# A change to a kernel

A Trainium2 kernel in raw Bass. Each change is traced through the code before it is run; then its result is given, and at the end why.

## The inputs

From the reference program:

~~~python
kernel_name = 'mk_seq_preln_d1_jaxref_r8_d4a0fb'
~~~

The reference program's inputs, by name, type and shape:

~~~text
L0_attn_x: float32 [2, 1024, 128]
L0_attn_Wq: float32 [512, 128]
L0_attn_Wk: float32 [512, 128]
L0_attn_Wv: float32 [1024, 128]
L0_attn_Wg: float32 [1024, 128]
L0_attn_Wo: float32 [128, 1024]
L0_attn_gn_weight: float32 [1024]
L0_attn_gn_bias: float32 [1024]
L0_ffn_centroids: float32 [8, 128]
L0_ffn_ln_g: float32 [8, 128]
L0_ffn_ln_b: float32 [8, 128]
L0_ffn_W1: float32 [8, 128, 512]
L0_ffn_b1: float32 [8, 512]
L0_ffn_W2: float32 [8, 512, 128]
L0_ffn_b2: float32 [8, 128]
~~~

## The kernel

This version passes the check below. Parts that the changes do not touch are left out, as marked.

~~~python
from contextlib import ExitStack
import numpy as np
import concourse.bass as bass
from concourse import mybir
F32 = mybir.dt.float32
F32R = mybir.dt.float32r
I32 = mybir.dt.int32
U32 = mybir.dt.uint32
ALU = mybir.AluOpType
ACT = mybir.ActivationFunctionType
AX = mybir.AxisListType
ds = bass.ds
P = 128
B, T, HID = 2, 1024, 128
H, D, V = 8, 64, 128
NC = T // P
HP = H // 2
E, F = 8, 512
FC = F // P
EPS = 1e-5
NTOK = B * T
NT = NTOK // P
SLOTS = NT + E - 1
SLOTW = 24
QT = NT
RING = 4
LEAD = RING + 1
LAG = LEAD + 1
_at = 0
def _col(n):
    global _at
    _at += n
    return slice(_at - n, _at)
C_ID = _col(P)
C_COS = _col(NC * D)
C_SIN = _col(NC * D)
C_GV = _col(H)
C_EPS = _col(H)
C_GCV = _col(HP * V)
C_MASK = _col(H * P)
C_PART = _col(1)
C_PAD = _col(1)
C_TRI = _col(P)
C_IOTA = _col(P)
C_SLOT = _col(SLOTW)
C_FIRST = _col(E)
C_STEP = _col(NT)
C_TOK = _col(NT)
C_ONES = _col(P)
C_ALL = _at
# ... lines 51 to 79 left out
def preln_retention_moe_kernel(nc, x_in, wqkvg_in, wo_in, gn_in, cen_in, lng_in, lnb_in,
                               w1_in, b1_in, w2_in, b2_in, const_in, out):
    ctx = ExitStack()
    with ctx:
        def sb(name, shape, dt=F32):
            return ctx.enter_context(nc.sbuf_tensor(name, shape, dt))
        def sem(name):
            return ctx.enter_context(nc.semaphore(name))
        payload = nc.dram_tensor("payload", (NTOK, 2 * HID), F32, kind="Internal").ap()
# ... lines 89 to 98 left out
        w1 = sb("w1", [P, E * F])
        w2 = sb("w2", [P, E, FC, HID])
        b2_rep = sb("b2_rep", [P, E * HID])
        b1 = sb("b1", [P, E * FC])
        xn = sb("xn", [P, B, HID])
        xT_hi = sb("xT_hi", [P, B, P], F32R)
# ... lines 105 to 132 left out
        bankA, bankB, bankC, bankD = [ctx.enter_context(nc.psum_tensor(f"bank{c}", [P, 512], F32)) for c in "ABCD"]
        ring = [bankA, bankD, bankB, bankC]
        bankU = [[ctx.enter_context(nc.psum_tensor(f"bankU{b}{par}", [P, 512], F32)) for par in range(2)] for b in range(B)]
        route = sb("route", [P, 128])
        best, first, rank, tile_f, row_f = [route[:, 2 * k:2 * k + 2] for k in range(5)]
        eq, chosen, before, placed = [route[:, 16 + 16 * k:32 + 16 * k].rearrange("p (b e) -> p b e", b=B) for k in range(4)]
# ... lines 139 to 155 left out
        erow = sgf[:, 0:1024].rearrange("p (r n) -> p r n", r=RING)
        eout = sgf[:, 1024:1536].rearrange("p (r n) -> p r n", r=RING)
        resid = sgf[:, 1536:2048].rearrange("p (r n) -> p r n", r=RING)
        exT = sgf[:, 2048:2048 + 2 * P].rearrange("p (a t) -> p a t", a=2)
        hidT = sgf[:, 2560:3584].rearrange("p (a c t) -> p a c t", a=2, c=FC)
        w1_cur = sb("w1_cur", [P, 2, F])
        w2_cur = sb("w2_cur", [P, RING, F])
        b1_cur = sb("b1_cur", [P, RING, FC])
        ident = cst[:, C_ID]
        cos_t = cst[:, C_COS].rearrange("p (n d) -> p n d", d=D)
        sin_t = cst[:, C_SIN].rearrange("p (n d) -> p n d", d=D)
        mask_t = cst[:, C_MASK].rearrange("p (a n) -> p a n", a=2)
        x_in_sem = [sem(f"x_in_sem{i}") for i in range(2)]
        id_in = sem("id_in")
        c_in = [sem(f"c_in{i}") for i in range(2)]
        w_in = [sem(f"w_in{i}") for i in range(3)]
        small_in = sem("small_in")
        wo_in_sem = sem("wo_in_sem")
        w1_in_sem = sem("w1_in_sem")
        w2_in_sem = sem("w2_in_sem")
        b_in = [sem("b1_in_sem"), sem("b2_in_sem")]
        w_hi_done, w_lo_done = sem("w_hi_done"), sem("w_lo_done")
        x_var, x_rstd, x_nb = sem("x_var"), sem("x_rstd"), sem("x_nb")
        xn_done = sem("xn_done")
        xT_mm, xT_hi_done, xT_lo_done = sem("xT_mm"), sem("xT_hi_done"), sem("xT_lo_done")
        g_mm, sg_done = sem("g_mm"), sem("sg_done")
        qk_mm, rot_mul, rot_add = sem("qk_mm"), sem("rot_mul"), sem("rot_add")
        v_mm, v_done = sem("v_mm"), sem("v_done")
        qkT_mm, qkT_done = sem("qkT_mm"), sem("qkT_done")
        sc_mm, sc_done = sem("sc_mm"), sem("sc_done")
        u_mm, u_var, u_rstd, z_done = sem("u_mm"), sem("u_var"), sem("u_rstd"), sem("z_done")
        kg_done, decayed, st_mm, st_done = sem("kg_done"), sem("decayed"), sem("st_mm"), sem("st_done")
        zT_mm, za_done, y_done, y_dve = sem("zT_mm"), sem("za_done"), sem("y_done"), sem("y_dve")
        wo_mm, x2_done = sem("wo_mm"), sem("x2_done")
        z_var, z_rstd, z_nb, z2_done, rn_done, rs_done = (sem(n) for n in ("z_var", "z_rstd", "z_nb", "z2_done", "rn_done", "rs_done"))
        z2T_mm, z2T_done, lg_mm, lg_done = sem("z2T_mm"), sem("z2T_done"), sem("lg_mm"), sem("lg_done")
        pay_out = sem("pay_out")
        dve = sem("dve_chain")
        pool_init, pool_chain = sem("pool_init"), sem("pool_chain")
        chosen_done, rank_mm, rank_read, one_done, ids_mm, ids_add = (
            sem(n) for n in ("chosen_done", "rank_mm", "rank_read", "one_done", "ids_mm", "ids_add"))
        columns_done, plan_done, table_done = sem("columns_done"), sem("plan_done"), sem("table_done")
        row_placed = sem("row_placed")
        e_in = [sem(f"e_in{i}") for i in range(RING)]
        e_out = [sem(f"e_out{i}") for i in range(RING)]
        totals_mm, slots_mm = sem("totals_mm"), sem("slots_mm")
        ezT_mm, exT_done, w1_done, w2_done, h_mm, hid_done = (
            sem(n) for n in ("ezT_mm", "exT_done", "w1_done", "w2_done", "h_mm", "hid_done"))
        y_mm, eo_done, resid_done = (sem(n) for n in ("y_mm", "eo_done", "resid_done"))
        block = ctx.enter_context(nc.Block())
        @block.sync
        def _(sp):
            x_rows = x_in.rearrange("b (n p) d -> p b n d", p=P)
            for b in range(B):
                sp.dma_start(x_all[:, b, 0:2, :], x_rows[:, b, 0:2, :]).then_inc(x_in_sem[0], 16)
            sp.dma_start(cst[:, C_ID], const_in[:, C_ID]).then_inc(id_in, 16)
            for i in range(3):
                sp.dma_start(w_raw[:, 1024 * i:1024 * i + 1024], wqkvg_in[:, 1024 * i:1024 * i + 1024]).then_inc(w_in[i], 16)
            sp.dma_start(cst[:, P:C_GCV.start], const_in[:, P:C_GCV.start]).then_inc(c_in[0], 16)
            for b in range(B):
                sp.dma_start(x_all[:, b, 2:NC, :], x_rows[:, b, 2:NC, :]).then_inc(x_in_sem[1], 16)
            sp.dma_start(cst[:, C_GCV.start:C_ALL], const_in[:, C_GCV.start:C_ALL]).then_inc(c_in[1], 16)
            sp.dma_start(gn[:, :, :], gn_in).then_inc(small_in, 16)
            sp.dma_start(cen[:, :], cen_in).then_inc(small_in, 16)
            sp.dma_start(lng[:, :], lng_in).then_inc(small_in, 16)
            sp.dma_start(lnb[:, :], lnb_in).then_inc(small_in, 16)
            sp.dma_start(wo[:, :, :], wo_in).then_inc(wo_in_sem, 16)
            sp.dma_start(w1[:, :], w1_in).then_inc(w1_in_sem, 16)
            sp.dma_start(w2[:, :, :, :], w2_in).then_inc(w2_in_sem, 16)
            sp.dma_start(b1[:, :], b1_in).then_inc(b_in[0], 16)
            sp.dma_start(b2_rep[:, :], b2_in.partition_broadcast(P)).then_inc(b_in[1], 16)
            def store_rows(n):
                sp.wait_ge(rn_done, n)
                sp.wait_ge(rs_done, n)
                sp.dma_start(payload.rearrange("(b n p) c -> p b n c", b=B, p=P)[:, :, ds(n - 1, 1), :]
                             .rearrange("p b a c -> p b (a c)"), rows[:, :, :]).then_inc(pay_out, 16)
            with sp.Fori(1, NC + 1) as n:
                store_rows(n)
        @block.gpsimd
        def _(pool):
            chain = {"base": 0, "n": 0}
            def link(ins):
                chain["n"] += 1
                ins.then_inc(pool_chain, 1)
                pool.wait_ge(pool_chain, chain["base"] + chain["n"])
            pool.memset(half_row[:, :], -0.5).then_inc(pool_init, 1)
            pool.memset(zero_u[:, :], 0).then_inc(pool_init, 1)
            pool.memset(table[:, :, :], 0).then_inc(pool_init, 1)
            pool.wait_ge(pool_init, 3)
            def rstd(out_ap, in_ap):
                return pool.tensor_tensor(out_ap, in_ap, half_row[:, 0:in_ap.shape[1]], ALU.pow)
            def rstd_heads(n, b):
                pool.wait_ge(u_var, 2 * n + b + 1)
                link(rstd(rs_u[:, b, :], ve_u[:, b, :]))
                pool.tensor_tensor(nb_u[:, b, :], mean_u[:, b, :], rs_u[:, b, :], ALU.mult).then_inc(u_rstd, 1)
            def decay_state(n, b):
                pool.wait_ge(u_mm, 2 * n + b + 1)
                pool.tensor_tensor(state[:, b, :], state[:, b, :], cst[:, C_GCV], ALU.mult).then_inc(decayed, 1)
            def rotate(n, i):
                pool.wait_ge(rot_mul, 4 * n + i + 1)
                pool.tensor_tensor(rot[:, i, :], rot[:, i, :], rot_sin[:, i % 2, :], ALU.add).then_inc(rot_add, 1)
            def gate(n, j):
                pool.wait_ge(za_done, 4 * n + j + 1)
                y = yT[:, 2 * j:2 * j + 2, :].rearrange("p h n -> p (h n)")
                pool.tensor_tensor(y, y, sg[:, ds(n % 2, 1), 2 * j:2 * j + 2, :].rearrange("p a h n -> p (a h n)"),
                                   ALU.mult).then_inc(y_done, 1)
            def weigh_keys(n, b):
                pool.wait_ge(rot_add, 4 * n + 2 * b + 2)
                pool.tensor_tensor(kg[:, b, :].rearrange("p (h d) -> p h d", h=H),
                                   rot[:, 2 * b + 1, :].rearrange("p (h d) -> p h d", h=H),
                                   cst[:, C_GV].unsqueeze(2).broadcast_to([P, H, D]), ALU.mult).then_inc(kg_done, 1)
            def step(n, prev2, prev, cur, next1, next2):
# ... lines 268 to 278 left out
                if cur:
                    rstd_heads(n, 0)
                    if prev and next1:
                        decay_state(n, 0)
                        decay_state(n, 1)
# ... lines 284 to 300 left out
            def rstd_x(i, c):
                pool.wait_ge(x_var, i + 1)
                link(rstd(rs_x[:, c], ve_x[:, c]))
                pool.tensor_tensor(nb_x[:, c], mean_x[:, c], rs_x[:, c], ALU.mult).then_inc(x_nb, 1)
# ... lines 305 to 323 left out
            def place(t, slot):
                pool.tensor_tensor(at[:, slot, :], table[:, ds(t, 1), :].rearrange("p a w -> p (a w)"), zero_u[:, :],
                                   ALU.add).then_inc(row_placed, 1)
            def gather(j, slot):
                pool.indirect_dma_start(out=erow[:, j, :], out_offset=None, in_=payload,
                                        in_offset=bass.IndirectOffsetOnAxis(ap=at[:, slot, 1:2], axis=0),
                                        bounds_check=last_token, oob_is_err=False).then_inc(e_in[j], 16)
            def scatter(j):
                pool.indirect_dma_start(out=out.rearrange("b t d -> (b t) d"), in_=eout[:, j, :], in_offset=None,
                                        out_offset=bass.IndirectOffsetOnAxis(ap=at[:, (j + 1) % RING, 0:1], axis=0),
                                        bounds_check=last_token, oob_is_err=False).then_inc(e_out[j], 16)
            def tile(k, j, turn, has_prev2, has_gather):
                if has_gather:
                    pool.wait_ge(resid_done, k + 1)
                    pool.wait_ge(ezT_mm, k + 2)
                if has_prev2:
                    pool.wait_ge(eo_done, k - 1)
                if not (isinstance(turn, int) and turn == 0):
                    if j > 0:
                        pool.wait_ge(e_out[j - 1], 16 * turn)
                    if j == RING - 1:
                        pool.wait_ge(e_out[j], 16 * turn)
                pool.wait_ge(row_placed, k + LEAD)
                place(k + LEAD, j)
                if has_gather:
                    gather(j, (j - 1) % RING)
                if has_prev2:
                    scatter((j - 2) % RING)
# ... lines 352 to 360 left out
            for j in range(RING):
                tile(j, j, 0, j > 1, True)
            with pool.Fori(1, (SLOTS - 7) // RING) as m:
                for j in range(RING):
                    tile(m * RING + j, j, m, True, True)
            for k in range(SLOTS - 7, SLOTS):
                tile(k, k % RING, k // RING, True, k + 4 < SLOTS)
            pool.wait_ge(eo_done, SLOTS - 1)
            pool.wait_ge(e_out[(SLOTS - 5) % RING], 16 * len(range((SLOTS - 5) % RING, SLOTS - 4, RING)))
            pool.wait_ge(row_placed, SLOTS + LEAD)
            place(SLOTS + LEAD, SLOTS % RING)
            scatter((SLOTS - 2) % RING)
            pool.wait_ge(eo_done, SLOTS)
            pool.wait_ge(row_placed, SLOTS + LEAD + 1)
            scatter((SLOTS - 1) % RING)
            for j in range(RING):
                pool.wait_ge(e_out[j], 16 * len(range(j, SLOTS, RING)))
        @block.scalar
        def _(act):
            def normalise_x(n):
                if isinstance(n, int) and n == 0:
                    act.wait_ge(x_nb, 1)
                else:
                    act.wait_ge(xT_mm, n)
                for b in range(B):
                    a = act.activation(xn[:, b, :], x_all[:, b, ds(n, 1), :].rearrange("p a d -> p (a d)"), ACT.Identity,
                                       scale=rs_x[:, ds(n * B + b, 1)], bias=nb_x[:, ds(n * B + b, 1)])
                a.then_inc(xn_done, 1)
            def x_high(n):
                act.wait_ge(xT_mm, n + 1)
                act.activation(xT_hi[:, :, :].rearrange("p b t -> p (b t)"), bankU[0][1][:, 0:B * P], ACT.Copy).then_inc(xT_hi_done, 1)
            def normalise_heads(n, b):
                act.wait_ge(u_rstd, 2 * n + b + 1)
                for h in range(H):
                    a = act.activation(z[:, b, h * V:(h + 1) * V], bankU[b][h % 2][:, (h // 2) * V:(h // 2 + 1) * V], ACT.Identity,
                                       scale=rs_u[:, b, h:h + 1], bias=nb_u[:, b, h:h + 1])
                a.then_inc(z_done, 1)
            def open_gate(n, prev2):
                for j in range(4):
                    act.wait_ge(g_mm, 4 * n + j + 1)
                    if prev2:
                        act.wait_ge(y_done, 4 * n - 7 + j)
                    act.activation(sg[:, ds(n % 2, 1), 2 * j:2 * j + 2, :].rearrange("p a h n -> p (a h n)"),
                                   ring[j][:, :], ACT.Silu).then_inc(sg_done, 1)
            def weigh_heads(n, j):
                act.wait_ge(zT_mm, 4 * n + 1 + j)
                for h in (2 * j, 2 * j + 1):
                    a = act.activation(yT[:, h, :], bankU[j // 2][j % 2][:, (h % 2) * 256:(h % 2) * 256 + 256], ACT.Identity,
                                       scale=gn[:, 0, h:h + 1], bias=gn[:, 1, h:h + 1])
                a.then_inc(za_done, 1)
            def copy_z2(n, bank):
                act.wait_ge(z2T_mm, n + 1)
                act.activation(z2T[:, :, :].rearrange("p b t -> p (b t)"), bank[:, 0:B * P], ACT.Copy).then_inc(z2T_done, 1)
            def copy_logits(n, bank):
                act.wait_ge(lg_mm, n + 1)
                act.activation(logit[:, :, :].rearrange("p b e -> p (b e)"), bank[:, 256:256 + B * E], ACT.Copy).then_inc(lg_done, 1)
            def copy_v(n):
                for i in range(4):
                    act.wait_ge(v_mm, 4 * n + i + 1)
                    act.activation(v_sb[:, i // 2, 512 * (i % 2):512 * (i % 2) + 512], ring[i][:, :], ACT.Copy).then_inc(v_done, 1)
            def copy_qk(n):
                for i in range(4):
                    act.wait_ge(qkT_mm, 4 * n + i + 1)
                    act.activation(qkT[:, i, :], ring[i][:, :], ACT.Copy).then_inc(qkT_done, 1)
            def step(n, prev2, prev, cur, next1, next2):
                if prev:
                    for j in range(4):
                        weigh_heads(n - 1, j)
                        if j == 1 and not cur:
                            copy_logits(n - 2, bankB)
                if next1:
# ... lines 432 to 436 left out
                if next1:
                    copy_v(n + 1)
                if prev and next1:
                    copy_z2(n - 1, bankU[0][0])
                if next2:
                    x_high(n + 2)
                if next1:
                    copy_qk(n + 1)
                if prev and next1:
                    copy_logits(n - 1, bankU[0][0])
                if cur:
                    normalise_heads(n, 1)
                if not next1:
                    copy_z2(n - 1, bankB)
                if not cur:
                    copy_logits(n - 1, bankB)
            for i in range(3):
                act.wait_ge(w_in[i], 16)
                act.activation(w_hi[:, 1024 * i:1024 * i + 1024], w_raw[:, 1024 * i:1024 * i + 1024], ACT.Copy).then_inc(w_hi_done, 1)
                if i == 0:
                    normalise_x(0)
                elif i == 1:
                    x_high(0)
            normalise_x(1)
            open_gate(0, False)
            copy_v(0)
            x_high(1)
            copy_qk(0)
            act.wait_ge(x_nb, 2)
            act.wait_ge(small_in, 64)
            step(0, False, False, True, True, True)
            step(1, False, True, True, True, True)
            with act.Fori(2, NC - 2) as n:
                step(n, True, True, True, True, True)
            step(NC - 2, True, True, True, True, False)
            step(NC - 1, True, True, True, False, False)
            step(NC, True, True, False, False, False)
            act.wait_ge(plan_done, 1)
            for w in (w1_in_sem, w2_in_sem, b_in[0]):
                act.wait_ge(w, 16)
            def fetch_weights(k, j):
                e = act.value_load(expert_i[0:1, ds(k, 1)], min_val=0, max_val=E - 1)
                act.activation(w1_cur[:, j % 2, :], w1[:, ds(e * F, F)], ACT.Copy)
                act.activation(b1_cur[:, j, :], b1[:, ds(e * FC, FC)], ACT.Copy).then_inc(w1_done, 1)
                act.activation(w2_cur[:, j, :], w2[:, :, :, :].rearrange("p e c d -> p (e c d)")[:, ds(e * F, F)],
                               ACT.Copy).then_inc(w2_done, 1)
            def tile(k, j, has_prev2):
                if has_prev2:
                    act.wait_ge(y_mm, k - 1)
                act.wait_ge(h_mm, k + 1)
                fetch_weights(k + 2, (j + 2) % RING)
            fetch_weights(0, 0)
            fetch_weights(1, 1)
            for j in range(RING):
                tile(j, j, j >= 2)
            with act.Fori(1, (SLOTS - 3) // RING) as m:
                for j in range(RING):
                    tile(m * RING + j, j, True)
            tile(SLOTS - 3, 0, True)
        @block.tensor
        def _(pe):
            def split3(out_ap, l_hi, l_lo, r_hi, r_lo):
                pe.matmul(out_ap, l_hi, r_hi, start=True, stop=False)
                pe.matmul(out_ap, l_hi, r_lo, start=False, stop=False)
                return pe.matmul(out_ap, l_lo, r_hi, start=False, stop=True)
            def x_turn(n):
                pe.wait_ge(xn_done, n + 1)
                for b in range(B):
                    mm = pe.transpose(bankU[0][1][:, b * P:(b + 1) * P], xn[:, b, :], ident)
                mm.then_inc(xT_mm, 1)
            def project_qk(n, free, values):
                pe.wait_ge(xT_lo_done, n + 1)
                for i in range(4):
                    pe.wait_ge(free, values[i])
                    s = slice(1024 + 512 * (i % 2), 1536 + 512 * (i % 2))
                    split3(ring[i][:, :], xT_hi[:, i // 2, :], xT_lo[:, i // 2, :], w_hi[:, s], w_lo[:, s]).then_inc(qk_mm, 1)
            def project_g(n, prev3):
                pe.wait_ge(xT_lo_done, n + 1)
                for j in range(4):
                    if not (isinstance(n, int) and n == 0):
                        pe.wait_ge(rot_mul, 4 * n + j + 1)
                        if j == 0 and prev3:
                            pe.wait_ge(rank_read, n - 2)
                    for c in (2 * j, 2 * j + 1):
                        s = slice(c * P, (c + 1) * P)
                        mm = split3(ring[j][:, (c % 2) * 256:(c % 2) * 256 + 256], w_hi[:, s], w_lo[:, s],
                                    xT_hi[:, :, :].rearrange("p b t -> p (b t)"), xT_lo[:, :, :].rearrange("p b t -> p (b t)"))
                    mm.then_inc(g_mm, 1)
            def project_v(n, prev3, prev2, prev):
                for i in range(4):
                    if not prev:
                        pe.wait_ge(rot_mul, 4 * n + i + 1)
                    elif i == 0:
                        if prev2:
                            pe.wait_ge(x2_done, n - 1)
                        else:
                            pe.wait_ge(sg_done, 4 * n + 1)
                    elif i >= 2:
                        pe.wait_ge(st_done, 2 * n - 3 + i)
                    elif prev3:
                        pe.wait_ge(ids_add, n - 2)
                    else:
                        pe.wait_ge(sg_done, 4 * n + 2)
                    s = slice(2048 + 512 * (i % 2), 2560 + 512 * (i % 2))
                    split3(ring[i][:, :], xT_hi[:, i // 2, :], xT_lo[:, i // 2, :], w_hi[:, s], w_lo[:, s]).then_inc(v_mm, 1)
            def turn_z(n, logits_read, has_x):
                pe.wait_ge(z_done, 2 * n + 2)
                for j in range(4):
                    if j == 0 and logits_read is not None:
                        pe.wait_ge(lg_done, logits_read)
                    if j == 1 and has_x:
                        pe.wait_ge(xT_lo_done, n + 3)
                    for h in (2 * j, 2 * j + 1):
                        for b in range(B):
                            c = (h % 2) * 256 + b * P
                            mm = pe.transpose(bankU[j // 2][j % 2][:, c:c + P], z[:, b, h * V:(h + 1) * V], ident)
                    mm.then_inc(zT_mm, 1)
            def turn_qk(n):
                for i in range(4):
                    pe.wait_ge(rot_add, 4 * n + i + 1)
                    pe.wait_ge(v_done, 4 * n + i + 1)
                    for p in range(HP):
                        mm = pe.transpose(ring[i][:, p * P:(p + 1) * P], rot[:, i, p * P:(p + 1) * P], ident)
                    mm.then_inc(qkT_mm, 1)
            def rank_tokens(n, bank):
                pe.wait_ge(chosen_done, n + 1)
                o = bank[:, 0:B * E]
                pe.matmul(o, cst[:, C_TRI], chosen.rearrange("p b e -> p (b e)"), start=True, stop=False)
                pe.matmul(o, cst[:, C_ONES], before.rearrange("p b e -> p (b e)"), start=False, stop=True).then_inc(rank_mm, 1)
            def spread_tokens(n):
                pe.wait_ge(one_done, n + 1)
                for b in range(B):
                    mm = pe.matmul(bankD[:, 0:P], one_tile[:, b, :, :].rearrange("p e q -> p (e q)"), one_row[:, b, :],
                                   start=(b == 0), stop=(b == B - 1))
                mm.then_inc(ids_mm, 1)
            def scores(n, b):
                pe.wait_ge(qkT_done, 4 * n + 2 * b + 2)
                for h in range(H):
                    par, p = h % 2, h // 2
                    q = qkT[par * D:(par + 1) * D, 2 * b, p * P:(p + 1) * P]
                    k = qkT[par * D:(par + 1) * D, 2 * b + 1, p * P:(p + 1) * P]
                    mm = pe.matmul(ring[2 * b + par][:, p * P:(p + 1) * P], k, q, start=True, stop=True)
                    if h >= H - 2:
                        mm.then_inc(sc_mm, 1)
            def project_out_pair(n, j):
                if j % 2 == 0:
                    pe.wait_ge(y_done, 4 * n + j // 2 + 1)
                else:
                    pe.wait_ge(y_dve, j // 2 + 1)
                for h in (2 * j, 2 * j + 1):
                    for b in range(B):
                        mm = pe.matmul([bankC, bankU[0][0]][b][:, 0:HID], yT[:, h, b * P:(b + 1) * P], wo[:, h, :],
                                       start=(h == 0), stop=(h == H - 1))
                return mm
            def project_out(n):
                pe.wait_ge(y_done, 4 * n + 4)
                for b in range(B):
                    for h in range(H):
                        mm = pe.matmul(bankA[:, b * HID:(b + 1) * HID], yT[:, h, b * P:(b + 1) * P], wo[:, h, :],
                                       start=(h == 0), stop=(h == H - 1))
                mm.then_inc(wo_mm, 1)
            def retain(n, b, prev):
# ... lines 599 to 602 left out
                for p in range(HP):
                    if prev:
                        for par in range(2):
                            hs = slice(par * D, (par + 1) * D)
                            pe.matmul(bankU[b][par][:, p * V:(p + 1) * V], qkT[hs, 2 * b, p * P:(p + 1) * P],
                                      state[hs, b, p * V:(p + 1) * V], start=True, stop=False)
                    for par in range(2):
                        h = 2 * p + par
                        mm = pe.matmul(bankU[b][par][:, p * V:(p + 1) * V], prob[:, b, par, p * P:(p + 1) * P],
                                       v_sb[:, b, h * V:(h + 1) * V], start=not prev, stop=True)
                mm.then_inc(u_mm, 1)
            def update_state(n, b):
                pe.wait_ge(kg_done, 2 * n + b + 1)
                pe.wait_ge(sg_done, 4 * n + 7 + b)
                for h in range(H):
                    par, p = h % 2, h // 2
                    mm = pe.matmul([bankB, bankC][b][par * D:(par + 1) * D, p * V:(p + 1) * V],
                                   kg[:, b, h * D:(h + 1) * D], v_sb[:, b, h * V:(h + 1) * V], start=True, stop=True)
                mm.then_inc(st_mm, 1)
            def turn_z2(n, bank):
                pe.wait_ge(z2_done, n + 1)
                for b in range(B):
                    mm = pe.transpose(bank[:, b * P:(b + 1) * P], z2[:, b, :], ident)
                mm.then_inc(z2T_mm, 1)
            def logits(n, bank):
                pe.wait_ge(z2T_done, n + 1)
                for b in range(B):
                    mm = pe.matmul(bank[:, 256 + b * E:256 + (b + 1) * E], z2T[:, b, :], cen[:, :], start=True, stop=True)
                mm.then_inc(lg_mm, 1)
            def step(n, prev2, prev, cur, next1, next2):
# ... lines 633 to 635 left out
                if prev:
                    turn_z(n - 1, (n - 1 if cur else n - 2) if prev2 else None, next1)
                if next1:
                    project_qk(n + 1, sc_done, [4 * n + i + 1 for i in range(4)])
                if not cur:
                    logits(n - 2, bankB)
                    pe.wait_ge(rank_read, n - 2)
                    project_out_pair(n - 1, 0)
                    project_out_pair(n - 1, 1)
                if cur and not next1:
                    retain(n, 0, prev)
                if prev2:
# ... lines 648 to 650 left out
                    elif cur:
                        pe.wait_ge(sc_done, 4 * n + 4)
                        rank_tokens(n - 2, bankC)
                    else:
                        pe.wait_ge(x2_done, n - 1)
                        rank_tokens(n - 2, bankA)
# ... lines 657 to 660 left out
                if cur:
                    retain(n, 1, prev)
                    if prev2 and next1:
                        pe.wait_ge(sg_done, 4 * n + 6)
                        spread_tokens(n - 2)
                if prev and cur:
                    if next1:
                        pe.wait_ge(sg_done, 4 * n + 5)
                    else:
                        pe.wait_ge(sc_done, 4 * n + 1)
                    project_out(n - 1)
                    if not next1:
                        pe.wait_ge(sc_done, 4 * n + 2)
                        spread_tokens(n - 2)
                if not cur:
                    project_out_pair(n - 1, 2)
                    project_out_pair(n - 1, 3).then_inc(wo_mm, 1)
                if next1:
# ... lines 679 to 681 left out
                    if prev:
                        pe.wait_ge(z_done, 2 * n + 1)
                        turn_z2(n - 1, bankU[0][0])
                elif cur:
                    pe.wait_ge(sc_done, 4 * n + 3)
                    turn_z2(n - 1, bankB)
                else:
                    pe.wait_ge(lg_done, n - 1)
                    turn_z2(n - 1, bankB)
# ... lines 691 to 696 left out
                if next1:
                    turn_qk(n + 1)
                if next1 and prev:
                    logits(n - 1, bankU[0][0])
            pe.wait_ge(id_in, 16)
            x_turn(0)
            pe.wait_ge(w_lo_done, 1)
            project_g(0, False)
            pe.wait_ge(w_lo_done, 2)
            project_qk(0, sg_done, [1, 2, 3, 4])
            pe.wait_ge(w_lo_done, 3)
            project_v(0, False, False, False)
            x_turn(1)
            turn_qk(0)
            step(0, False, False, True, True, True)
            pe.wait_ge(c_in[1], 16)
            pe.wait_ge(small_in, 64)
            pe.wait_ge(wo_in_sem, 16)
            step(1, False, True, True, True, True)
            with pe.Fori(2, NC - 2) as n:
                step(n, True, True, True, True, True)
            step(NC - 2, True, True, True, True, False)
            step(NC - 1, True, True, True, False, False)
            step(NC, True, True, False, False, False)
            pe.wait_ge(chosen_done, NC)
            for i, a in enumerate((before, chosen)):
                mm = pe.matmul(bankC[:, 0:E], cst[:, C_ONES], a[:, B - 1, :], start=(i == 0), stop=(i == 1))
            mm.then_inc(totals_mm, 1)
            pe.wait_ge(x2_done, NC)
            rank_tokens(NC - 1, bankA)
            pe.wait_ge(ids_add, NC - 1)
            spread_tokens(NC - 1)
            pe.wait_ge(columns_done, 1)
            pe.wait_ge(ids_add, NC)
            pe.matmul(bankC[:, 0:SLOTW], ids[:, :], slot_col[:, :], start=True, stop=True).then_inc(slots_mm, 1)
            def turn_rows(k, j, turn):
                pe.wait_ge(e_in[j], 16 * (turn + 1))
                if not (isinstance(k, int) and k < 2):
                    pe.wait_ge(exT_done, k - 1)
                pe.transpose([bankA, bankB][j % 2][:, 0:P], erow[:, j, HID:2 * HID], ident).then_inc(ezT_mm, 1)
            def first_layer(k, j):
                pe.wait_ge(w1_done, k + 1)
                pe.wait_ge(exT_done, k + 1)
                if not (isinstance(k, int) and k < 2):
                    pe.wait_ge(hid_done, k - 1)
                for c in range(FC):
                    mm = pe.matmul(bankU[0][j % 2][:, c * P:(c + 1) * P], w1_cur[:, j % 2, c * P:(c + 1) * P], exT[:, j % 2, :],
                                   start=True, stop=True)
                mm.then_inc(h_mm, 1)
            def second_layer(k, j):
                pe.wait_ge(w2_done, k + 1)
                pe.wait_ge(hid_done, k + 1)
                if not (isinstance(k, int) and k < 2):
                    pe.wait_ge(eo_done, k - 1)
                for c in range(FC):
                    mm = pe.matmul(bankU[1][j % 2][:, 0:HID], hidT[:, j % 2, c, :], w2_cur[:, j, c * HID:(c + 1) * HID],
                                   start=(c == 0), stop=(c == FC - 1))
                mm.then_inc(y_mm, 1)
            def tile(k, j, turn, has_prev, has_next2):
                first_layer(k, j)
                if has_next2:
                    turn_rows(k + 2, (j + 2) % RING, turn + (j + 2) // RING)
                if has_prev:
                    second_layer(k - 1, (j - 1) % RING)
            turn_rows(0, 0, 0)
            first_layer(0, 0)
            turn_rows(1, 1, 0)
            turn_rows(2, 2, 0)
            for j in range(1, RING):
                tile(j, j, 0, j > 0, True)
            with pe.Fori(1, (SLOTS - 3) // RING) as m:
                for j in range(RING):
                    tile(m * RING + j, j, m, True, True)
            for j in range(3):
                tile(SLOTS - 3 + j, j, SLOTS // RING, True, j < 1)
            second_layer(SLOTS - 1, (SLOTS - 1) % RING)
        @block.vector
        def _(eng):
            chain = {"base": 0, "n": 0}
            def link(ins):
                chain["n"] += 1
                ins.then_inc(dve, 1)
                eng.wait_ge(dve, chain["base"] + chain["n"])
            def merge_stats(st, mean, tmp):
                eng.tensor_tensor(tmp[0], st[:, :, 1], st[:, :, 4], ALU.subtract)
                eng.tensor_tensor(tmp[1], st[:, :, 2], st[:, :, 5], ALU.add)
                link(eng.tensor_tensor(tmp[2], st[:, :, 1], st[:, :, 4], ALU.add))
                eng.tensor_scalar(mean, tmp[2], -0.5, None, ALU.mult)
                link(eng.tensor_tensor(tmp[0], tmp[0], tmp[0], ALU.mult))
                link(eng.scalar_tensor_tensor(out=tmp[1], in0=tmp[0], scalar=P / 4.0, in1=tmp[1], op0=ALU.mult, op1=ALU.add))
            def x_low(n):
                eng.wait_ge(xT_hi_done, n + 1)
                eng.tensor_tensor(xT_lo[:, :, :].rearrange("p b t -> p (b t)"), bankU[0][1][:, 0:B * P],
                                  xT_hi[:, :, :].rearrange("p b t -> p (b t)").bitcast(F32), ALU.subtract).then_inc(xT_lo_done, 1)
            def rotate(n, i, prev):
                eng.wait_ge(qk_mm, 4 * n + i + 1)
                src = ring[i][:, :].rearrange("p (h d) -> p h d", h=H)
                cos = cos_t[:, ds(n, 1), :].broadcast_to([P, H, D])
                if i % 2 and prev:
                    eng.wait_ge(kg_done, 2 * n - 1 + i // 2)
                eng.tensor_tensor(rot[:, i, :].rearrange("p (h d) -> p h d", h=H), src, cos, ALU.mult)
                if i >= 2:
                    eng.wait_ge(rot_add, 4 * n + i - 1)
                swapped = ring[i][:, :].rearrange("p (h s d) -> p h s d", h=H, s=2)[:, :, ::-1, :]
                sin = sin_t[:, ds(n, 1), :].rearrange("p a (s d) -> p a s d", s=2).broadcast_to([P, H, 2, D // 2])
                eng.tensor_tensor(rot_sin[:, i % 2, :].rearrange("p (h s d) -> p h s d", h=H, s=2), swapped, sin,
                                  ALU.mult).then_inc(rot_mul, 1)
            def head_stats(n, b):
                eng.wait_ge(u_mm, 2 * n + b + 1)
                for h in range(H):
                    ins = eng.bn_stats(st_u[:, b, h, :], bankU[b][h % 2][:, (h // 2) * V:(h // 2 + 1) * V])
                link(ins)
                merge_stats(st_u[:, b, :, :], mean_u[:, b, :], tmp_u)
                eng.scalar_tensor_tensor(out=ve_u[:, b, :], in0=tmp_u[1], scalar=1.0 / V, in1=cst[:, C_EPS],
                                         op0=ALU.mult, op1=ALU.add).then_inc(u_var, 1)
            def gate(n, j):
                eng.wait_ge(za_done, 4 * n + j + 1)
                y = yT[:, 2 * j:2 * j + 2, :].rearrange("p h n -> p (h n)")
                eng.tensor_tensor(y, y, sg[:, n % 2, 2 * j:2 * j + 2, :].rearrange("p h n -> p (h n)"), ALU.mult).then_inc(y_dve, 1)
            def state_add(n, b, has_prev):
                eng.wait_ge(st_mm, 2 * n + b + 1)
                bank = [bankB, bankC][b]
                if has_prev:
                    eng.wait_ge(decayed, 2 * n - 2 + b + 1)
                    ins = eng.tensor_tensor(state[:, b, :], bank[:, :], state[:, b, :], ALU.add)
                else:
                    ins = eng.tensor_copy(state[:, b, :], bank[:, :])
                ins.then_inc(st_done, 1)
            def per_token(ap, n):
                return ap.unsqueeze(2).broadcast_to([P, B, n])
# ... lines 827 to 842 left out
            def add_tokens(n):
                eng.wait_ge(ids_mm, n + 1)
                eng.tensor_tensor(ids[:, :], ids[:, :], bankD[:, 0:P], ALU.add).then_inc(ids_add, 1)
            def choose(n):
                eng.wait_ge(lg_done, n + 1)
                link(eng.tensor_tensor(before[:, 0, :], before[:, 1, :], chosen[:, 1, :], ALU.add))
                link(eng.tensor_reduce(best, logit[:, :, :], AX.X, ALU.max))
                link(eng.tensor_tensor(eq, logit[:, :, :], per_token(best, E), ALU.is_ge))
                link(eng.tensor_tensor(eq, eq, cst[:, C_FIRST].unsqueeze(1).broadcast_to([P, B, E]), ALU.mult))
                link(eng.tensor_reduce(first, eq, AX.X, ALU.max))
                link(eng.tensor_tensor(chosen, eq, per_token(first, E), ALU.is_equal))
                eng.tensor_tensor(before[:, 1, :], before[:, 0, :], chosen[:, 0, :], ALU.add).then_inc(chosen_done, 1)
                eng.wait_ge(chosen_done, n + 1)
            def step(n, prev2, prev, cur, next1, next2):
                if cur:
                    for i in range(4):
                        eng.wait_ge(sc_mm, 4 * n + i + 1)
                        eng.tensor_tensor(prob[:, i // 2, i % 2, :], ring[i][:, :], mask_t[:, i % 2, :], ALU.mult).then_inc(sc_done, 1)
                if not cur:
                    gate(n - 1, 1)
                if prev2:
                    choose(n - 2)
                if not cur:
                    gate(n - 1, 3)
                if next1:
                    for i in range(4):
                        rotate(n + 1, i, True)
                if prev2 and (next1 or not cur):
                    place_tokens(n - 2, bankA)
                if cur:
                    head_stats(n, 0)
                    head_stats(n, 1)
                if prev2 and next1:
                    add_tokens(n - 2)
                if cur and not next1:
                    place_tokens(n - 2, bankC)
                if prev:
                    eng.wait_ge(wo_mm, n)
                    if cur:
                        eng.tensor_tensor(x2[:, :, :], x_all[:, :, ds(n - 1, 1), :].rearrange("p b a d -> p b (a d)"),
                                          bankA[:, 0:B * HID].rearrange("p (b d) -> p b d", b=B), ALU.add).then_inc(x2_done, 1)
                    else:
                        for b in range(B):
                            ins = eng.tensor_tensor(x2[:, b, :], x_all[:, b, n - 1, :], [bankC, bankU[0][0]][b][:, 0:HID], ALU.add)
                        ins.then_inc(x2_done, 1)
                    eng.wait_ge(x2_done, n)
                    for b in range(B):
                        ins = eng.bn_stats(st_z[:, b, :], x2[:, b, :])
                    link(ins)
                    merge_stats(st_z, mean_z, tmp_z)
                    eng.tensor_scalar(var_z, tmp_z[1], 1.0 / P, None, ALU.mult)
# ... lines 894 to 897 left out
                if prev:
                    eng.wait_ge(z_rstd, 2 * n - 1)
                    for b in range(B):
                        ins = eng.tensor_scalar(z2[:, b, :], x2[:, b, :], mean_z[:, b:b + 1], rs_z[:, b:b + 1], ALU.add, ALU.mult)
                    ins.then_inc(z2_done, 1)
                    eng.wait_ge(z2_done, n)
                    if prev2:
                        eng.wait_ge(pay_out, 16 * n - 16)
                    eng.wait_ge(z_rstd, 2 * n)
                    for b in range(B):
                        ins = eng.tensor_scalar(rows[:, b, HID:2 * HID], z2[:, b, :], rs2_z[:, b:b + 1], None, ALU.mult)
                    ins.then_inc(rn_done, 1)
                if cur and not next1:
                    add_tokens(n - 2)
                if next2:
                    x_low(n + 2)
            def x_stats(i, n0, n1):
                eng.wait_ge(x_in_sem[i], 16 * B)
                for n in range(n0, n1):
                    for b in range(B):
                        ins = eng.bn_stats(st_x[:, n * B + b, :], x_all[:, b, n, :])
                link(ins)
                c = slice(n0 * B, n1 * B)
                merge_stats(st_x[:, c, :], mean_x[:, c], [t[:, c] for t in tmp_x])
                eng.tensor_scalar(ve_x[:, c], tmp_x[1][:, c], 1.0 / P, EPS, ALU.mult, ALU.add).then_inc(x_var, 1)
# ... lines 923 to 937 left out
            x_low(1)
            step(0, False, False, True, True, True)
            step(1, False, True, True, True, True)
            links = 5 + 4 + 2 * 4 + 6
            base = chain["n"]
            with eng.Fori(2, NC - 2) as n:
                chain.update(base=(n - 2) * links + base, n=0)
                step(n, True, True, True, True, True)
                assert chain["n"] == links, chain["n"]
            chain.update(base=(NC - 4) * links + base, n=0)
            step(NC - 2, True, True, True, True, False)
            step(NC - 1, True, True, True, False, False)
            step(NC, True, True, False, False, False)
            choose(NC - 1)
            add_tokens(NC - 2)
            eng.wait_ge(totals_mm, 1)
            link(eng.tensor_tensor(over, bankC[:, 0:E].unsqueeze(2).broadcast_to([P, E, QT]),
                                   cst[:, C_STEP].unsqueeze(1).broadcast_to([P, E, QT]), ALU.is_gt))
            link(eng.tensor_reduce(ntile, over, AX.X, ALU.add))
            eng.tensor_scalar(spare, ntile, -1.0, float(QT), ALU.mult, ALU.add)
            link(eng.tensor_tensor_scan(tile_end, ntile, zero8, 0.0, ALU.add, ALU.add))
            place_tokens(NC - 1, bankA)
            link(eng.tensor_tensor(below, tile_end.unsqueeze(1).broadcast_to([P, SLOTW, E]),
                                   cst[:, C_SLOT].unsqueeze(2).broadcast_to([P, SLOTW, E]), ALU.is_le))
            link(eng.tensor_tensor(below2, below, spare.unsqueeze(1).broadcast_to([P, SLOTW, E]), ALU.mult))
            link(eng.tensor_reduce(col, below2, AX.X, ALU.add))
            link(eng.tensor_tensor(col, col, cst[:, C_SLOT], ALU.add))
            eng.tensor_scalar(slot_col[:, :], col, cst[:, C_PART], None, ALU.is_equal).then_inc(columns_done, 1)
            add_tokens(NC - 1)
            link(eng.tensor_reduce(passed, below, AX.X, ALU.add))
            eng.tensor_scalar(expert_i[:, :], passed[0:1, :], float(E - 1), None, ALU.min).then_inc(plan_done, 1)
            eng.wait_ge(slots_mm, 1)
            link(eng.tensor_scalar(empty, bankC[:, 0:SLOTW], 0.0, cst[:, C_PAD], ALU.is_equal, ALU.mult))
            eng.tensor_scalar(table[:, 0:SLOTW, 1], bankC[:, 0:SLOTW], -1.0, 0.0, ALU.add, ALU.max)
            eng.scalar_tensor_tensor(out=table[:, LAG:LAG + SLOTW, 0], in0=bankC[:, 0:SLOTW], scalar=-1.0, in1=empty, op0=ALU.add,
                                     op1=ALU.add).then_inc(table_done, 1)
            eng.wait_ge(b_in[1], 16)
            def take_rows(k, j, turn, e):
                eng.wait_ge(ezT_mm, k + 1)
                eng.tensor_scalar(exT[:, j % 2, :], [bankA, bankB][j % 2][:, 0:P], lng[:, ds(e, 1)], lnb[:, ds(e, 1)],
                                  ALU.mult, ALU.add).then_inc(exT_done, 1)
                if not (isinstance(k, int) and k < RING):
                    eng.wait_ge(eo_done, k - 3)
                eng.wait_ge(e_in[j], 16 * (turn + 1))
                eng.tensor_tensor(resid[:, j, :], erow[:, j, 0:HID], b2_rep[:, ds(e * HID, HID)], ALU.add).then_inc(resid_done, 1)
            def hidden(k, j, has_prev2):
                eng.wait_ge(w1_done, k + 1)
                if has_prev2:
                    eng.wait_ge(y_mm, k - 1)
                eng.wait_ge(h_mm, k + 1)
                for c in range(FC):
                    ins = eng.tensor_scalar(hidT[:, j % 2, c, :], bankU[0][j % 2][:, c * P:(c + 1) * P], b1_cur[:, j, c:c + 1], 0.0,
                                            ALU.add, ALU.max)
                ins.then_inc(hid_done, 1)
            def finish(k, j):
                eng.wait_ge(y_mm, k + 1)
                eng.wait_ge(resid_done, k + 1)
                eng.tensor_tensor(eout[:, j, :], bankU[1][j % 2][:, 0:HID], resid[:, j, :], ALU.add).then_inc(eo_done, 1)
            def expert(k):
                return eng.value_load(expert_i[0:1, ds(k, 1)], min_val=0, max_val=E - 1)
            def tile(k, j, turn, has_prev, has_next2, stored=None):
                e = expert(k + 2) if has_next2 else None
                hidden(k, j, stored is not None or j >= 2)
                if has_next2:
                    take_rows(k + 2, (j + 2) % RING, turn + (j + 2) // RING, e)
                if stored is not None and j > 0:
                    eng.wait_ge(e_out[j - 1], stored)
                if stored is not None and j == RING - 1:
                    eng.wait_ge(e_out[j], stored)
                if has_prev:
                    finish(k - 1, (j - 1) % RING)
            eng.wait_ge(plan_done, 1)
            for j in range(2):
                take_rows(j, j, 0, expert(j))
            for j in range(RING):
                tile(j, j, 0, j > 0, True)
            with eng.Fori(1, (SLOTS - 3) // RING) as m:
                for j in range(RING):
                    tile(m * RING + j, j, m, True, True, 16 * m)
            for j in range(3):
                tile(SLOTS - 3 + j, j, SLOTS // RING, True, j < 1, 16 * (SLOTS // RING))
            eng.wait_ge(e_out[2], 16 * (SLOTS // RING))
            finish(SLOTS - 1, (SLOTS - 1) % RING)
def kernel(L0_attn_x, L0_attn_Wq, L0_attn_Wk, L0_attn_Wv, L0_attn_Wg, L0_attn_Wo, L0_attn_gn_weight, L0_attn_gn_bias,
           L0_ffn_centroids, L0_ffn_ln_g, L0_ffn_ln_b, L0_ffn_W1, L0_ffn_b1, L0_ffn_W2, L0_ffn_b2):
    import concourse.bacc as bacc
    from concourse.bass_utils import run_bass_kernel_spmd
    def a(v):
        return np.asarray(v)
    c = np.ascontiguousarray
    ins = {
        "x": c(a(L0_attn_x)),
        "wqkvg": c(np.concatenate([a(w) for w in (L0_attn_Wg, L0_attn_Wq, L0_attn_Wk, L0_attn_Wv)], 0).T),
        "wo": c(a(L0_attn_Wo).reshape(HID, H, V).transpose(2, 1, 0)),
        "gn": c(np.stack([a(L0_attn_gn_weight), a(L0_attn_gn_bias)]).reshape(2, H, V).transpose(2, 0, 1)),
        "cen": c(a(L0_ffn_centroids).T),
        "lng": c(a(L0_ffn_ln_g).T),
        "lnb": c(a(L0_ffn_ln_b).T),
        "w1": c(a(L0_ffn_W1).transpose(1, 0, 2).reshape(HID, E * F)),
        "b1": c(a(L0_ffn_b1).reshape(E, FC, P).transpose(2, 0, 1).reshape(P, E * FC)),
        "w2": c(a(L0_ffn_W2).reshape(E, FC, P, HID).transpose(2, 0, 1, 3)),
        "b2": c(a(L0_ffn_b2).reshape(-1)),
        "constants": constants(),
    }
    nc = bacc.Bacc("TRN2", target_bir_lowering=False, num_devices=1)
    args = [nc.dram_tensor(f"in_{n}", v.shape, mybir.dt.from_np(v.dtype), kind="ExternalInput").ap() for n, v in ins.items()]
    out = nc.dram_tensor("out", (B, T, HID), F32, kind="ExternalOutput").ap()
    preln_retention_moe_kernel(nc, *args, out)
    r = run_bass_kernel_spmd(nc, [{f"in_{n}": v for n, v in ins.items()}], core_ids=[0])
    return r.results[0]["out"]
~~~

## The check

Each version is built for the chip and then run in the instruction-level simulator with its race detector on. The run must end, and the outputs must be finite and agree with the reference within bounds. A version can fail by a data race, a semaphore race, a deadlock, NaN or inf, wrong values, a read of memory that it has not written, or a refusal by the build. The simulator fills memory that was never written with NaN and refuses most reads of bytes that still belong to an earlier tile.

## Change 1, to the kernel above

~~~diff
--- before.py
+++ after.py
@@ -199,8 +199,8 @@
         e_in = [sem(f"e_in{i}") for i in range(RING)]
         e_out = [sem(f"e_out{i}") for i in range(RING)]
         totals_mm, slots_mm = sem("totals_mm"), sem("slots_mm")
-        ezT_mm, exT_done, w1_done, w2_done, h_mm, hid_done = (
-            sem(n) for n in ("ezT_mm", "exT_done", "w1_done", "w2_done", "h_mm", "hid_done"))
+        ezT_mm, exT_done, w1_done, w2_done, h_mm, hid_part, hid_done = (
+            sem(n) for n in ("ezT_mm", "exT_done", "w1_done", "w2_done", "h_mm", "hid_part", "hid_done"))
         y_mm, eo_done, resid_done = (sem(n) for n in ("y_mm", "eo_done", "resid_done"))
         block = ctx.enter_context(nc.Block())
         @block.sync
@@ -745,10 +745,14 @@
                 mm.then_inc(h_mm, 1)
             def second_layer(k, j):
                 pe.wait_ge(w2_done, k + 1)
-                pe.wait_ge(hid_done, k + 1)
+                last = isinstance(k, int) and k == SLOTS - 1
+                if not last:
+                    pe.wait_ge(hid_done, k + 1)
                 if not (isinstance(k, int) and k < 2):
                     pe.wait_ge(eo_done, k - 1)
                 for c in range(FC):
+                    if last:
+                        pe.wait_ge(hid_part, c + 1)
                     mm = pe.matmul(bankU[1][j % 2][:, 0:HID], hidT[:, j % 2, c, :], w2_cur[:, j, c * HID:(c + 1) * HID],
                                    start=(c == 0), stop=(c == FC - 1))
                 mm.then_inc(y_mm, 1)
@@ -759,10 +763,8 @@
                 if has_prev:
                     second_layer(k - 1, (j - 1) % RING)
             turn_rows(0, 0, 0)
-            first_layer(0, 0)
             turn_rows(1, 1, 0)
-            turn_rows(2, 2, 0)
-            for j in range(1, RING):
+            for j in range(RING):
                 tile(j, j, 0, j > 0, True)
             with pe.Fori(1, (SLOTS - 3) // RING) as m:
                 for j in range(RING):
@@ -988,7 +990,10 @@
                 for c in range(FC):
                     ins = eng.tensor_scalar(hidT[:, j % 2, c, :], bankU[0][j % 2][:, c * P:(c + 1) * P], b1_cur[:, j, c:c + 1], 0.0,
                                             ALU.add, ALU.max)
-                ins.then_inc(hid_done, 1)
+                    if isinstance(k, int) and k == SLOTS - 1:
+                        ins.then_inc(hid_part, 1)
+                if not (isinstance(k, int) and k == SLOTS - 1):
+                    ins.then_inc(hid_done, 1)
             def finish(k, j):
                 eng.wait_ge(y_mm, k + 1)
                 eng.wait_ge(resid_done, k + 1)
~~~

### Trace

**Step 1. The hunks.**
- Semaphores: a new `hid_part` is unpacked between `h_mm` and `hid_done`, seven names from seven strings.
- PE `second_layer`: for `k == SLOTS - 1` the wait on `hid_done` is replaced by `pe.wait_ge(hid_part, c + 1)` before each of the FC matmuls into `bankU[1][j % 2]`, which read `hidT[:, j % 2, c, :]`.
- PE prologue: `first_layer(0, 0)` and `turn_rows(2, 2, 0)` leave the straight code, and the tile loop starts at j = 0. Touched: bankA, bankB, `bankU[0][0]`, `ezT_mm`, `h_mm`.
- DVE `hidden`: for `k == SLOTS - 1` each chunk increments `hid_part`, and `hid_done` is not incremented.

**Step 2. Constants.** NT = 2048 / 128 = 16, SLOTS = 16 + 8 - 1 = 23, FC = 4, RING = 4. The last slot is 22, with j = 2 and parity 0. The semaphores declared in the printed code come to about 92 with the new one, against the 256 on the core, of which some are reserved.

**Step 3. New prologue order.** `tile(0, 0, 0, False, True)` runs `first_layer(0, 0)`, then `turn_rows(2, 2, 0 + 2 // 4)`, which is `turn_rows(2, 2, 0)`, and no second layer.
- Before: turn 0, first 0, turn 1, turn 2, tile 1.
- After: turn 0, turn 1, first 0, turn 2, tile 1.

The only move is that `turn_rows(1)` now precedes `first_layer(0)`. No call is lost or doubled, so `ezT_mm` and `h_mm` keep their totals of 23 each.

**Step 4. Can the swap block?** `turn_rows(1, 1, 0)` waits for `e_in[1] >= 16` and, since k < 2, nothing else.
- Does the gather into ring place 1 depend on `first_layer(0)`? The Pool's `tile(0)` waits `ezT_mm >= 2` before it gathers slot 4 into place 0, and `tile(1)` comes later with `ezT_mm >= 3`. The first gather for place 1 must therefore come before the tiles, in Pool lines left out.
- In the old order the same Pool `tile(0)` needed `turn_rows(1)` to have run. PE had by then waited in `first_layer(0)` for `w1_done >= 1` and `exT_done >= 1`. These come from ACT `fetch_weights(0, 0)` and DVE `take_rows(0)`, and both still run without `turn_rows(1)`.
- After the swap, DVE `take_rows(0)` posts `exT_done` = 1 and then waits `e_in[0] >= 16`. `take_rows(1)` waits `ezT_mm >= 2`, which now arrives sooner.
- Could that first gather wait on `h_mm` in hidden lines? The printed Pool code uses no `h_mm`. The left-out lines are not guessed at.

On the printed lines the new order opens no cycle.

**Step 5. Was bankB protected by the waits now skipped?** `turn_rows(1)` writes `bankB[:, 0:P]`, and it used to follow `first_layer(0)`'s waits on ACT (`w1_done`) and DVE (`exT_done`). The last earlier users of bankB are `turn_z2(NC - 1, bankB)` and `logits(NC - 1, ...)` on PE, with ACT's `copy_z2(n - 1, bankB)` and `copy_logits(n - 1, bankB)` at step NC.
- `copy_logits` posts `lg_done` = NC.
- DVE `choose(NC - 1)` waits `lg_done >= NC`, and `columns_done` is posted later on DVE.
- PE executes `pe.wait_ge(columns_done, 1)` before the slot matmul, and so before every `turn_rows`.

The ACT reads are therefore ordered before the new write. DVE's earlier reads of bankB, in `prob` and `state_add`, are followed by awaited increments (`sc_done`, `st_done`) and lie well before `columns_done`. This access is closed by `columns_done`.

**Step 6. Other banks and buffers around the swap.**
- `turn_rows(2)` overwrites bankA. Its wait is `exT_done >= 1`, posted after `take_rows(0)` read bankA. The line is unchanged.
- `turn_rows(3)` in `tile(1)` writes bankB after `exT_done >= 2`.
- DVE may now write `exT[:, 1]` in `take_rows(1)` while `first_layer(0)` reads `exT[:, 0]`: columns 2176 to 2303 of `sgf` against 2048 to 2175, disjoint.
- `take_rows(2)` rewrites `exT[:, 0]` only after `hidden(0)` has waited `h_mm >= 1`.
- `erow[:, 1]` is read after `e_in[1]` reaches its full 16, the count at which the Trainium skill's DMA page says all the data has landed.

**Step 7. Does an earlier `ezT_mm` release the Pool too early?** At k = 0 the Pool waits `resid_done >= 1` and `ezT_mm >= 2`. It then rewrites `at[:, 0]` and gathers into `erow[:, 0]`. The readers of `erow[:, 0]` are `turn_rows(0)` (value 1) and the residual add (`resid_done`). The gather of slot 1, which used the index row at t = 1, is complete, because `turn_rows(1)` waited on `e_in[1]`. `first_layer(0)` reads neither `at` nor `erow`, so losing its place before value 2 exposes nothing.

**Step 8. Where does `last` become true?** The PE Fori gives m = 1 to 4, k = 4 to 19, with non-int k. The tail tiles are 20, 21 and 22, whose second layers are 19, 20 and 21. The final `second_layer(SLOTS - 1, 2)` is the only call with int 22. On DVE, `tile(SLOTS - 3 + 2, 2, ...)` is the only `hidden` with int 22. The two sides match.

**Step 9. `hid_done` now ends at 22; who needs 23?** `second_layer(21)` needs 22, supplied by `hidden(0)` to `hidden(21)`. `first_layer(22)` needs 21. Only the last second layer needed 23, and that wait is gone. No printed line is left short.

**Step 10. Run the last slot.** `hidden(22)` waits `w1_done >= 23` (ACT fetches 0 to 22), `y_mm >= 21` and `h_mm >= 23`. PE posts `h_mm` = 23 in `tile(22)` before `second_layer(21)`, so the waits are met. DVE then issues four chunks, and `hid_part` goes 1, 2, 3, 4. PE meets `w2_done >= 23` and `eo_done >= 21`, the latter from `finish(20)` in DVE's `tile(21)`. It then waits 1 to 4 in turn. `finish(21)` follows `hidden(22)` on DVE and needs `y_mm >= 22`, which `second_layer(21)` supplies independently. No circle forms.

**Step 11. Does value c + 1 identify chunk c?** DVE is the only incrementer, and the Trainium skill describes its queue as strict FIFO, with engine-attached increments firing on completion. Each chunk has its own attached increment, so value c + 1 covers chunks 0 to c. `hidT[:, 0]` is free to be rewritten because `y_mm >= 21` covers `second_layer(20)`.

**Step 12. PSUM during the overlap.** DVE reads `bankU[0][0]` while PE accumulates in `bankU[1][0]`: different banks, so the collision rule of the Trainium skill's PSUM page is not met. The accumulation group starts at c = 0 and stops at c = 3, and no other matmul enters that bank in between, so no other start flag clears its bits. `finish(22)` reads after `y_mm >= 23`, posted by the last matmul.

**Step 13. Weighing.** No fault is found on the printed lines. The riskiest new access is the early transpose into bankB, closed by `pe.wait_ge(columns_done, 1)` through `lg_done`. Next is the chunked read of `hidT`, closed by `pe.wait_ge(hid_part, c + 1)`. The remaining doubt lies in the left-out Pool prologue. The forecast is a pass.

Verdict before the run: it passes the check (chance of passing: 94 in 100).

### Result

The version passed the check.

## Why change 1 passed

A near version failed with a data race:

~~~text
PsumBankConflict: PSUM bank conflict (core 0): Activation READ(bankU00) and the earlier DVE READ(bankU00) both use PSUM bank 4, partitions 0-31, and nothing orders them: the earlier instruction is DVE instruction #832 and engine Activation is only synchronized with DVE instructions through #823.
[cut]
~~~

From that version to this one (the hunks that bear on the fault; 3 others are left out):

~~~diff
--- before.py
+++ after.py
@@ -494,11 +494,4 @@
                     tile(m * RING + j, j, True)
             tile(SLOTS - 3, 0, True)
-            k, j = SLOTS - 1, (SLOTS - 1) % RING
-            act.wait_ge(y_mm, k - 1)
-            act.wait_ge(h_mm, k + 1)
-            for c in range(FC // 2, FC):
-                a = act.activation(hidT[:, j % 2, c, :], bankU[0][j % 2][:, c * P:(c + 1) * P], ACT.Relu,
-                                   bias=b1_cur[:, j, c:c + 1])
-            a.then_inc(last_half_done, 1)
         @block.tensor
         def _(pe):
@@ -988,13 +984,15 @@
                 eng.tensor_tensor(resid[:, j, :], erow[:, j, 0:HID], b2_rep[:, ds(e * HID, HID)], ALU.add).then_inc(resid_done, 1)
             def hidden(k, j, has_prev2):
-                last = isinstance(k, int) and k == SLOTS - 1
                 eng.wait_ge(w1_done, k + 1)
                 if has_prev2:
                     eng.wait_ge(y_mm, k - 1)
                 eng.wait_ge(h_mm, k + 1)
-                for c in range(FC // 2 if last else FC):
+                for c in range(FC):
                     ins = eng.tensor_scalar(hidT[:, j % 2, c, :], bankU[0][j % 2][:, c * P:(c + 1) * P], b1_cur[:, j, c:c + 1], 0.0,
                                             ALU.add, ALU.max)
-                ins.then_inc(hid_done, 1)
+                    if isinstance(k, int) and k == SLOTS - 1:
+                        ins.then_inc(hid_part, 1)
+                if not (isinstance(k, int) and k == SLOTS - 1):
+                    ins.then_inc(hid_done, 1)
             def finish(k, j):
                 eng.wait_ge(y_mm, k + 1)
~~~

The last slot, k = 22, has parity 0, so its hidden layer sits in `bankU[0][0]`. In this version DVE alone reads that bank there: `for c in range(FC):` runs all four chunks on one engine. The overlap it opens is with PE, which writes `bankU[1][j % 2]`, another bank, and `pe.wait_ge(hid_part, c + 1)` holds each matmul until its `hidT` chunk is written.

The near version split the read. DVE did `range(FC // 2 if last else FC)` and ACT did `range(FC // 2, FC)` from the same bank. ACT waited only on `y_mm` and `h_mm`, both incremented by PE, so nothing ordered it after DVE's chunks for slot 22. The message says this: "Activation READ(bankU00) and the earlier DVE READ(bankU00)", with ACT synchronized only through #823 while the DVE read is #832. It gives no source lines, but the removed loop is the only printed ACT read of `bankU[0][0]` in the expert phase, and without it the version passed.

The deciding rule is in the Trainium skill's PSUM page and agrees with the message: two engines on one bank and quadrant collide even when both read and the columns are disjoint. By that page the near version could harm a chip run, if the two reads overlap in time (not run). The kernel before the change was protected by the same all-DVE loop.

The trace in hindsight. The forecast was right. Step 12 decided it, by placing DVE's reads in `bankU[0][0]` and PE's writes in `bankU[1][0]`; steps 9 to 11 closed the chunk handshake, with `hid_part` reaching 4 and `hid_done` ending at 22. Recounted: 92 semaphores, k = 4 to 19 in the loop, tail tiles 20, 21 and 22. No step's conclusion is false here, but step 5's list of DVE's reads of bankB leaves out `rotate`, which reads it as `ring[2]`; that read too precedes `columns_done` on DVE. Step 4 left the first gather for place 1 to Pool lines not printed, and step 7 took that gather's index row from the same place. The pass settles, for the simulator, that the swapped prologue neither blocks nor races.

To carry over. When the last tile's work is split to start the next matmul sooner, check which engines touch each PSUM bank at once: chunks handed from one engine to PE in another bank are sound with a wait per chunk, while two engines reading one bank and quadrant need an order even at disjoint columns.
